# A change to a kernel

A Trainium2 kernel in raw Bass. Each change is traced through the code before it is run; then its result is given, and at the end why.

## The inputs

From the reference program:

~~~python
kernel_name = 'mk_flamingo_gated_d1_seqx_r8_6bb5d5'
~~~

The reference program's inputs, by name, type and shape:

~~~text
x: float32 [64, 128, 128]
ctx_1024: float32 [64, 77, 128]
mask_1x1xSxS2_ik0: int32 [1, 1, 128, 77]
g_xattn: float32 [1]
g_ffn: float32 [1]
L0_xattn_Wq: float32 [8, 8]
L0_xattn_Wk: float32 [8, 8]
L0_xattn_Wv: float32 [8, 8]
L0_xattn_Wo: float32 [128, 128]
L0_xattn_bo: float32 [128]
L0_ffn_shared_w1: float32 [256, 128]
L0_ffn_shared_w2: float32 [128, 256]
L0_ffn_expert_w1: float32 [8, 256, 128]
L0_ffn_expert_w2: float32 [8, 128, 256]
L0_ffn_router_w: float32 [8, 128]
L0_ffn_ln_gamma: float32 [128]
L0_ffn_ln_beta: float32 [128]
~~~

## The kernel

This version passes the check below. Parts that the changes do not touch are left out, as marked.

~~~python
import numpy as np
import concourse.bass as bass
from concourse import mybir
from contextlib import ExitStack
FP32 = mybir.dt.float32
BF16 = mybir.dt.bfloat16
I32 = mybir.dt.int32
FP32R = mybir.dt.float32r
ALU = mybir.AluOpType
ACT = mybir.ActivationFunctionType
AX = mybir.AxisListType
P = 128
B, SQ, D = 64, 128, 128
SK = 77
H = 16
HD = D // H
GH = 4
G = H // GH
GR = P // G
GK = GH * SK
SP = SK + 1
CH = 3
CR = GH * SP // CH
PIECES = 6
QB = 4
NQ = B // QB
XC = 8
QUANT = 14
E, F = 8, 256
FB = F // P
NE = E + 1
EPS = 1e-5
TOKENS = B * SQ
REGION = TOKENS + P
ROW = D + 4
NT = -(-(TOKENS // P + E - 1) // 12) * 12
LG = 384
RK = LG + 4 * 8
TOT = RK + 4 * 8
PARTS = 3
MR = P - SK
PAYS = 4
SLOTS = 6
NG = NT // 2 // SLOTS
MASKED = -1e20
BANK = 512
def ge(eng, sem, value):
    if not isinstance(value, int) or value > 0:
        eng.wait_ge(sem, value)
def build(nc, A):
    ctx = ExitStack()
    with ctx:
        def sb(name, shape, dt=FP32):
            return ctx.enter_context(nc.sbuf_tensor(name, shape, dt))
        def sem(name):
            return ctx.enter_context(nc.semaphore(name))
        PS = ctx.enter_context(nc.psum_tensor("PS", [P, 8, BANK], FP32))
        X = sb("X", [P, B, ROW])
        ctxq = sb("ctxq", [CR, 2, QB, CH, D])
        own = sb("own", [CR, CH, GR])
        ident = sb("ident", [P, P])
        identb = sb("identb", [P, P], BF16)
        ones = sb("ones", [P, P])
# ... lines 64 to 79 left out
        MT = sb("MT", [P, P])
        WVO = sb("WVO", [P, D])
# ... lines 82 to 84 left out
        tgf = sb("tgf", [P, 1])
        bo = sb("bo", [P, D])
        gamma = sb("gamma", [P, 1])
        beta = sb("beta", [P, 1])
        w1n = sb("w1n", [P, NE, FB, D])
        w2n = sb("w2n", [P, NE, F])
        wabs = sb("wabs", [P, NE, FB])
        half = sb("half", [P, NE, FB])
        nhalf = sb("nhalf", [P, NE, FB])
        wabs2 = sb("wabs2", [P, NE])
        half2 = sb("half2", [P, NE])
        nhalf2 = sb("nhalf2", [P, NE])
        rw = sb("rw", [E, D])
        carrier = sb("carrier", [P, 1])
        RWT = sb("RWT", [P, E])
        st = sb("st", [P, B, 6])
        mv = sb("mv", [P, B, 2])
        ve = sb("ve", [P, B])
        sd = sb("sd", [P, B])
        rstd = sb("rstd", [P, B])
        nmr = sb("nmr", [P, B])
        xn = sb("xn", [P, QB, D])
        hx = sb("hx", [P, QB, D])
        bo_part = sb("bo_part", [P, 3, D], BF16)
        bo_rest = sb("bo_rest", [P, D])
        bo3 = sb("bo3", [P, D], BF16)
        xT = sb("xT", [P, 2, QB * P])
        ctxp = sb("ctxp", [SK, QB, D])
        ctxT = sb("ctxT", [P, QB * SK])
        kp = sb("kp", [P, QB, SK])
        kbd = sb("kbd", [P, 2, QB, GH, SP])
        vm = sb("vm", [CR, 2, CH, G, GR])
        nm = sb("nm", [P, 2, H])
        nm_rest = sb("nm_rest", [P, H])
        nm3 = sb("nm3", [P, PARTS * H], BF16)
        shared = sb("shared", [P, 2 * G * CH * P])
        PT = shared[0:CR, :].rearrange("p (s g c) -> p s g c", s=2, g=G)
        rinv = sb("rinv", [P, P])
        oT = sb("oT", [P, P])
        lg = sb("lg", [P, B, E])
        lmax = sb("lmax", [P, B])
        eq = sb("eq", [P, QB, E])
        rank = sb("rank", [P, E])
        best = sb("best", [P, B])
        gate = sb("gate", [P, QB, E])
        zeroq = sb("zeroq", [P, QB])
        place = sb("place", [P, QB, E])
# ... lines 132 to 141 left out
        trib = sb("trib", [P, P], BF16)
        onesb = sb("onesb", [P, P], BF16)
        eqb = sb("eqb", [P, B, E], BF16)
        region0 = sb("region0", [P, NE])
# ... lines 146 to 161 left out
        xh = sb("xh", [P, 2, 2, D])
        hT = sb("hT", [P, 2, 2 * P])
        h1s = shared[:, 0:4 * F].rearrange("p (s f c) -> p s f c", s=2, f=FB)
        h1r = shared[:, 4 * F:8 * F].rearrange("p (s a f c) -> p s a f c", s=2, a=2, f=FB)
        res = sb("res", [P, SLOTS, 2, D])
        W2T = sb("W2T", [P, NE, FB, P])
        neg = sb("neg", [P, F])
        W1T = sb("W1T", [P, NE, FB, P], BF16)
        tin = sb("tin", [P, SLOTS, 2, ROW])
        rest = sb("rest", [P, 2 * P])
        hpart = sb("hpart", [P, 2, 3, 2 * P], BF16)
        x_in = [sem(f"x_in{c}") for c in range(XC)]
        qk_in, w_in, ffw_in = sem("qk_in"), sem("w_in"), sem("ffw_in")
        masks_early, qk_ready, MT_psum, MT_copied = (sem(x) for x in ("masks_early", "qk_ready", "MT_psum", "MT_copied"))
        pairs_ready, lists_ready = sem("pairs_ready"), sem("lists_ready")
        ctx_in = [sem("ctx_in0"), sem("ctx_in1")]
        ctx_zeroed = sem("ctx_zeroed")
        pool_c, dve_c = sem("pool_step"), sem("dve_step")
        consts_ready, var_ready, sd_ready, stats_ready = (sem(x) for x in ("consts_ready", "var_ready", "sd_ready", "stats_ready"))
        tanh_ready, bd_ready, wo_psum, wo_copied = (sem(x) for x in ("tanh_ready", "bd_ready", "wo_psum", "wo_copied"))
        wvo_psum, quantised, wT_psum, wT_copied = (sem(x) for x in ("wvo_psum", "quantised", "wT_psum", "wT_copied"))
        bo_ready, top_ready, gexp_ready = (sem(x) for x in ("bo_ready", "top_ready", "gexp_ready"))
        xn_ready, vm_ready = sem("xn_ready"), sem("vm_ready")
        xT_psum, xT_copied = sem("xT_psum"), sem("xT_copied")
        ctxT_psum, ctxT_copied, ctxp_in = sem("ctxT_psum"), sem("ctxT_copied"), sem("ctxp_in")
        kp_psum, kp_copied, kbd_ready = sem("kp_psum"), sem("kp_copied"), sem("kbd_ready")
        maskpad_ready = sem("maskpad_ready")
        maskT_psum, maskT_copied = sem("maskT_psum"), sem("maskT_copied")
        scores_ready, max_ready = sem("scores_ready"), sem("max_ready")
        split_step, nm_split = sem("split_step"), sem("nm_split")
        nmT_psum, moving_ready = sem("nmT_psum"), sem("moving_ready")
        shifted, exp_done = sem("shifted"), sem("exp_done")
        pv_done, o_ready, proj_done, x1_done = sem("pv_done"), sem("o_ready"), sem("proj_done"), sem("x1_done")
        x1_stats, rinv_done = sem("x1_stats"), sem("rinv_done")
        h_ready, hT_psum, hT_copied, logits_done = sem("h_ready"), sem("hT_psum"), sem("hT_copied"), sem("logits_done")
        aggregated, logits_kept = sem("aggregated"), sem("logits_kept")
        root_step = sem("root_step")
        eq_ready, ranks_psum, pos_ready, tables_ready = (sem(x) for x in ("eq_ready", "ranks_psum", "pos_ready", "tables_ready"))
        rw_psum, rw_copied = sem("rw_psum"), sem("rw_copied")
        thresholds_ready, w2_scaled = sem("thresholds_ready"), sem("w2_scaled")
        sorted_out = [sem(f"sorted_out{k}") for k in range(PAYS)]
        pads_out, carried = sem("pads_out"), sem("carried")
        tile_in = [sem(f"tile_in{k}") for k in range(SLOTS)]
        xh_ready, tileT_psum, tileT_copied, h_part, split_done = (sem(x) for x in ("xh_ready", "tileT_psum", "tileT_copied", "h_part", "split_done"))
        zs_psum, zr_psum, silu_done, y_psum, y_sum, res_ready = (sem(x) for x in ("zs_psum", "zr_psum", "silu_done", "y_psum", "y_sum", "res_ready"))
        out_done = [sem(f"out_done{k}") for k in range(SLOTS)]
        block = ctx.enter_context(nc.Block())
        N_W = 8
        FIRST = B // XC
        @block.sync
        def _(sp):
            def load_x(c):
                n = B // XC
                sp.dma_start(X[:, c * n:(c + 1) * n, 0:D],
                             A["x"][c * n:(c + 1) * n].rearrange("b q d -> q b d")).then_inc(x_in[c], 16)
            def load_ctx(q, s):
                ge(sp, vm_ready, QB * (q - 1))
                for i in range(GH):
                    row, end = i * SP, i * SP + SK
                    while row < end:
                        c = row // CR
                        stop = min(end, (c + 1) * CR)
                        k = row - i * SP
                        sp.dma_start(ctxq[row - c * CR:stop - c * CR, s, :, c, :],
                                     A["ctx"][bass.ds(q * QB, QB), k:k + stop - row].rearrange("b k d -> k b d")).then_inc(ctx_in[s], 16)
                        row = stop
            def load_ctxp(q):
                ge(sp, ctxT_psum, q)
                sp.dma_start(ctxp[:], A["ctx"][q * QB:(q + 1) * QB].rearrange("b k d -> k b d")).then_inc(ctxp_in, 16)
# ... lines 231 to 256 left out
            sp.wait_ge(pads_out, 16 * NE)
            def group(g, first=False):
                for k in range(SLOTS):
                    if not first:
                        sp.wait_ge(out_done[k], 32 * g)
                    for a in range(2):
                        row = sp.value_load(tile_row[0:1, bass.ds((g * SLOTS + k) * 2 + a, 1)], min_val=0, max_val=E * REGION)
                        sp.dma_start(tin[:, k, a, :], A["rows"][bass.ds(row, P), :]).then_inc(tile_in[k], 16)
            group(0, True)
            with sp.Fori(0, NG - 1) as gi:
                group(gi + 1)
# ... lines 268 to 270 left out
        def _(pool):
            n = [0]
            def step(ins):
                n[0] += 1
                ins.then_inc(pool_c, 1)
                pool.wait_ge(pool_c, n[0])
            def band(t, pattern, base_lo, base_hi, cm):
                step(nc.gpsimd.affine_select(out=t, in_=t, compare_op=ALU.is_ge, fill=0.0, base=base_lo,
                                             pattern=pattern, channel_multiplier=cm))
                step(nc.gpsimd.affine_select(out=t, in_=t, compare_op=ALU.is_ge, fill=0.0, base=base_hi,
                                             pattern=[[-s, c] for s, c in pattern], channel_multiplier=-cm))
            step(nc.gpsimd.memset(ident[:], 0.0))
            step(nc.gpsimd.affine_select(out=ident[:], in_=ident[:], compare_op=ALU.not_equal, fill=1.0,
                                         base=0, pattern=[[-1, P]], channel_multiplier=1))
            step(nc.gpsimd.memset(headsel[:], 1.0))
            band(headsel[:], [[-HD, H], [0, HD]], 0, HD - 1, 1)
            step(nc.gpsimd.memset(onesb[:], 1.0))
            step(nc.gpsimd.tensor_copy(identb[:], ident[:]))
            step(nc.gpsimd.memset(maskpad[:], 0.0))
            pool.sem_inc(masks_early, 1)
            step(nc.gpsimd.memset(ctxq[:], 0.0))
            pool.sem_inc(ctx_zeroed, 1)
            step(nc.gpsimd.memset(kbd[:], 0.0))
            step(nc.gpsimd.tensor_tensor(rowsel[:], headsel[:, 0:GH, 0], headsel[:, GH:2 * GH, 0], ALU.add))
            for g in (2, 3):
                step(nc.gpsimd.tensor_tensor(rowsel[:], rowsel[:], headsel[:, g * GH:(g + 1) * GH, 0], ALU.add))
            step(nc.gpsimd.memset(vm[:], 0.0))
            step(nc.gpsimd.memset(own[:], 1.0))
# ... lines 299 to 302 left out
            def expand_keys(b):
                q, j = b // QB, b % QB
                pool.wait_ge(kp_copied, q + 1)
                ge(pool, shifted, 2 * (b - 2 * QB) + 2)
                nc.gpsimd.tensor_tensor(kbd[:, q % 2, j, :, 0:SK], kp[:, j].unsqueeze(1).broadcast_to([P, GH, SK]),
                                        rowsel[:].unsqueeze(2).broadcast_to([P, GH, SK]), ALU.mult).then_inc(kbd_ready, 1)
# ... lines 309 to 314 left out
            for part_ in range(PARTS):
                step(nc.gpsimd.affine_select(out=pairs, in_=pairs, compare_op=ALU.not_equal, fill=1.0,
                                             base=-part_ * H, pattern=[[-1, H], [0, SK]], channel_multiplier=1))
            pool.sem_inc(pairs_ready, 1)
            def build_lists():
                step(nc.gpsimd.affine_select(out=trib[:], in_=onesb[:], compare_op=ALU.is_ge, fill=0.0, base=-1,
                                             pattern=[[1, P]], channel_multiplier=-1))
                for i in range(E):
                    step(nc.gpsimd.memset(rank[:, i:i + 1], float(E - i)))
                for i in range(NE):
                    step(nc.gpsimd.memset(region0[:, i:i + 1], float(i * REGION)))
                step(nc.gpsimd.iota(num_i[:], pattern=[[1, NT]], base=0, channel_multiplier=0))
                step(nc.gpsimd.tensor_copy(num[:], num_i[:]))
                step(nc.gpsimd.iota(tok_i[:], pattern=[[SQ, B]], base=0, channel_multiplier=1))
                step(nc.gpsimd.tensor_copy(X[:, :, D + 3:ROW].bitcast(I32), tok_i[:].unsqueeze(2)))
                step(nc.gpsimd.memset(padding[:], 0.0))
                step(nc.gpsimd.memset(padding[:, ROW - 1:ROW].bitcast(I32), TOKENS))
                pool.sem_inc(lists_ready, 1)
            def two_heads(t, chunk, group_):
                return bass.AP(t.tensor, t.offset, [list(t.ap[0]), [chunk + HD, CH], [group_, G], [1, 2 * HD]])
            def make_vm(b):
                q, j = b // QB, b % QB
                if j == 0:
                    pool.wait_ge(ctx_in[q % 2], 16 * PIECES * (q // 2 + 1))
                ge(pool, pv_done, b - 1)
                nc.gpsimd.tensor_tensor(two_heads(vm[:, b % 2], P, GR), two_heads(ctxq[:, q % 2, j], D, GR),
                                        two_heads(own[:], GR, 0), ALU.mult).then_inc(vm_ready, 1)
            def split_max(b):
                pool.wait_ge(max_ready, 2 * b + 2)
                ge(pool, nmT_psum, b)
                nc.gpsimd.tensor_copy(nm3[:, 0:H], nm[:, b % 2]).then_inc(split_step, 1)
                pool.wait_ge(split_step, 3 * b + 1)
                nc.gpsimd.tensor_tensor(nm_rest[:], nm[:, b % 2], nm3[:, 0:H], ALU.subtract).then_inc(split_step, 1)
                pool.wait_ge(split_step, 3 * b + 2)
                nc.gpsimd.tensor_copy(nm3[:, H:2 * H], nm_rest[:]).then_inc(split_step, 1)
                pool.wait_ge(split_step, 3 * b + 3)
                nc.gpsimd.tensor_tensor(nm3[:, 2 * H:3 * H], nm_rest[:], nm3[:, H:2 * H], ALU.subtract).then_inc(nm_split, 1)
            def root(q, part_):
                of = slice(q * QB, (q + 1) * QB)
                if part_ == 0:
                    pool.wait_ge(aggregated, QB * (q + 1))
                for k, (to, in0, in1, op) in enumerate((
                        (veq[:], mv[:, of, 1], var_scale[:], ALU.mult), (veq[:], veq[:], var_add[:], ALU.add),
                        (invq[:], veq[:], mhalf[:], ALU.pow), (sdq[:], invq[:], invq[:], ALU.mult),
                        (sdq[:], sdq[:], veq[:], ALU.mult), (sdq[:], sdq[:], mhalf[:], ALU.mult),
                        (sdq[:], sdq[:], threehalf[:], ALU.add), (X[:, of, D], invq[:], sdq[:], ALU.mult),
                        (X[:, of, D + 1], mv[:, of, 0], X[:, of, D], ALU.mult), (X[:, of, D + 1], X[:, of, D + 1], minus[:], ALU.mult))):
                    if (k >= 4) == part_:
                        nc.gpsimd.tensor_tensor(to, in0, in1, op).then_inc(root_step, 1)
                        pool.wait_ge(root_step, 10 * q + k + 1)
            def row_of(idx):
                return bass.IndirectOffsetOnAxis(ap=idx.bitcast(mybir.dt.uint32), axis=0)
            def store_rows(b):
                pool.wait_ge(pos_ready, b // QB + 1)
                nc.gpsimd.indirect_dma_start(out=A["rows"][:, :], out_offset=row_of(pos_i[:, b:b + 1]),
                                             in_=X[:, b, :], in_offset=None).then_inc(sorted_out[b % PAYS], 16)
            for b in range(B + 3):
                q, j = b // QB, b % QB
                if j == 0 and q >= 2:
                    root(q - 2, 1)
                if 1 <= b < B + 1:
                    make_vm(b - 1)
                if b >= 1 and b + QB - 1 < B:
                    expand_keys(b + QB - 1)
                if j == 3 and q >= 1:
                    root(q - 1, 0)
                if q >= 4:
                    store_rows(b - 4 * QB)
                if b < B:
                    split_max(b)
                if b == 0:
                    build_lists()
            root(NQ - 1, 0)
            root(NQ - 1, 1)
            for b in range(B - 4 * QB + 3, B):
                store_rows(b)
            def carry(n):
                pool.wait_ge(carried, n + 1)
                nc.gpsimd.tensor_tensor(carrier[:], rank[:, 0:1], rank[:, 0:1], ALU.add).then_inc(carried, 1)
            nc.gpsimd.memset(carrier[:], 0.0).then_inc(carried, 1)
            def group(g):
                for k in range(SLOTS):
                    pool.wait_ge(res_ready, g * SLOTS + k + 1)
                    carry(g * SLOTS + k)
                    for a in range(2):
                        nc.gpsimd.indirect_dma_start(out=A["out"].rearrange("b q d -> (b q) d"),
                                                     out_offset=row_of(tin[:, k, a, ROW - 1:ROW]),
                                                     in_=res[:, k, a, :], in_offset=None,
                                                     bounds_check=TOKENS - 1, oob_is_err=False).then_inc(out_done[k], 16)
            with pool.Fori(0, NG) as gi:
                group(gi)
        @block.vector
        def _(dve):
            n = [0]
            def step(ins, signal=None):
                if signal is not None:
                    ins.then_inc(signal, 1)
                    dve.wait_ge(signal, 1)
                    return
                n[0] += 1
                ins.then_inc(dve_c, 1)
                dve.wait_ge(dve_c, n[0])
            def gather_stats(lo, hi):
                for b in range(lo, hi):
                    if b % (B // XC) == 0:
                        dve.wait_ge(x_in[b // (B // XC)], 16)
                    ins = nc.vector.bn_stats(st[:, b, :], X[:, b, 0:D])
                step(ins)
                for b in range(lo, hi):
                    ins = nc.vector.bn_aggr(mv[:, b, :], st[:, b, :])
                step(ins)
            def add_eps(of, nth):
                nc.vector.tensor_scalar(ve[:, of], mv[:, of, 1], EPS, None, ALU.add).then_inc(var_ready, 1)
                dve.wait_ge(var_ready, nth)
            def scales(of, nth):
                dve.wait_ge(sd_ready, nth)
                step(nc.vector.reciprocal(rstd[:, of], sd[:, of]))
                step(nc.vector.tensor_tensor(sd[:, of], rstd[:, of], rstd[:, of], ALU.mult))
                step(nc.vector.tensor_tensor(sd[:, of], sd[:, of], ve[:, of], ALU.mult))
                step(nc.vector.tensor_scalar(sd[:, of], sd[:, of], -0.5, 1.5, ALU.mult, ALU.add))
                step(nc.vector.tensor_tensor(rstd[:, of], rstd[:, of], sd[:, of], ALU.mult))
                step(nc.vector.tensor_scalar(rstd[:, of], rstd[:, of], seen[:], None, ALU.mult))
                nc.vector.scalar_tensor_tensor(nmr[:, of], mv[:, of, 0], -1.0, rstd[:, of], ALU.mult, ALU.mult).then_inc(stats_ready, 1)
                dve.wait_ge(stats_ready, nth)
# ... lines 439 to 442 left out
            step(ins, qk_ready)
            step(nc.vector.tensor_scalar(maskneg[:], mask_i[:].unsqueeze(1).broadcast_to([P, GH, SK]), 0.0, MASKED,
                                         ALU.is_equal, ALU.mult))
            step(nc.vector.tensor_scalar(maskpad[:, MR:P], mask_i[:], 0.0, MASKED, ALU.is_equal, ALU.mult), maskpad_ready)
            step(nc.vector.tensor_reduce(seen[:], maskneg[:, 0], AX.X, ALU.max))
            step(nc.vector.tensor_scalar(seen[:], seen[:], 0.0, None, ALU.is_equal))
            gather_stats(0, FIRST)
            add_eps(slice(0, FIRST), 1)
            dve.wait_ge(MT_psum, 1)
            step(nc.vector.tensor_copy(MT[:], PS[:, 1, 0:P]), MT_copied)
            scales(slice(0, FIRST), 1)
            dve.wait_ge(w_in, 16 * N_W)
            step(nc.vector.tensor_tensor(wv_bd[:], wv8[:].unsqueeze(1).broadcast_to([P, H, HD]), headsel[:], ALU.mult))
            dve.wait_ge(tanh_ready, 1)
            step(nc.vector.tensor_scalar(bo[:], bo[:], tgx[:], None, ALU.mult), bd_ready)
            dve.wait_ge(wo_psum, 1)
            step(nc.vector.tensor_copy(woT[:], PS[:, 0, 0:P]), wo_copied)
            dve.wait_ge(wvo_psum, 1)
            step(nc.vector.tensor_scalar(WVO[:], PS[:, 0, 0:D], tgx[:], None, ALU.mult))
            dve.wait_ge(rw_psum, 1)
            step(nc.vector.tensor_copy(RWT[:], PS[:, 4, 0:E]), rw_copied)
            def split_bias():
                step(nc.vector.tensor_copy(bo_part[:, 0], bo[:]))
                step(nc.vector.tensor_tensor(bo_rest[:], bo[:], bo_part[:, 0], ALU.subtract))
                step(nc.vector.tensor_copy(bo_part[:, 1], bo_rest[:]))
                step(nc.vector.tensor_tensor(bo_rest[:], bo_rest[:], bo_part[:, 1], ALU.subtract))
                step(nc.vector.tensor_copy(bo_part[:, 2], bo_rest[:]))
                step(nc.vector.tensor_scalar(bo3[:], bo_part[:, 0], ident[:, 0:1], None, ALU.mult))
                step(nc.vector.scalar_tensor_tensor(bo3[:], bo_part[:, 1], ident[:, 1:2], bo3[:], ALU.mult, ALU.add))
                step(nc.vector.scalar_tensor_tensor(bo3[:], bo_part[:, 2], ident[:, 2:3], bo3[:], ALU.mult, ALU.add), bo_ready)
            split_bias()
            def take_max(b, u):
                dve.wait_ge(scores_ready, 2 * b + u + 1)
                ge(dve, nm_split, b - 1)
                nc.vector.tensor_reduce(nm[:, b % 2, 2 * u * GH:2 * (u + 1) * GH].rearrange("p (g i) -> p g i", g=2),
                                        PS[:, 0:2, 0:GK].rearrange("p g (i k) -> p g i k", k=SK),
                                        AX.X, ALU.max, negate=True).then_inc(max_ready, 1)
            def normalise(b):
                dve.wait_ge(pv_done, b + 1)
                nc.vector.reciprocal(rinv[:], PS[:, 7, P:2 * P]).then_inc(rinv_done, 1)
                dve.wait_ge(rinv_done, b + 1)
                ge(dve, proj_done, b)
                nc.vector.tensor_tensor(oT[:], PS[:, 7, 0:P], rinv[:], ALU.mult).then_inc(o_ready, 1)
            def residual(b):
                dve.wait_ge(proj_done, b + 1)
                xb = X[:, b, 0:D]
                nc.vector.tensor_tensor(xb, xb, PS[:, 7, 2 * P:3 * P], ALU.add).then_inc(x1_done, 1)
                dve.wait_ge(x1_done, b + 1)
                nc.vector.bn_stats(st[:, bass.ds(b, 1), :].squeeze(1), xb).then_inc(x1_stats, 1)
            def aggregate(b):
                dve.wait_ge(x1_stats, b + 1)
                nc.vector.bn_aggr(mv[:, b, :], st[:, b, :]).then_inc(aggregated, 1)
            def quad_of(q):
                return slice(q * QB, (q + 1) * QB)
            shape = [P, QB, E]
            def best_logit(q, bank):
                step(nc.vector.tensor_reduce(lmax[:, quad_of(q)], PS[:, bank, LG:RK].rearrange("p (b e) -> p b e", e=E), AX.X, ALU.max))
                nc.vector.tensor_tensor(lg[:, quad_of(q)], PS[:, bank, LG:RK].rearrange("p (b e) -> p b e", e=E),
                                        lmax[:, quad_of(q)].unsqueeze(2).broadcast_to(shape), ALU.subtract).then_inc(top_ready, 1)
                dve.wait_ge(top_ready, q + 1)
            def mark_equals(q):
                step(nc.vector.tensor_tensor(eq[:], lg[:, quad_of(q)], zeroq[:].unsqueeze(2).broadcast_to(shape), ALU.is_equal))
                step(nc.vector.tensor_tensor(eq[:], eq[:], rank[:].unsqueeze(1).broadcast_to(shape), ALU.mult))
            def choose(q):
                step(nc.vector.tensor_reduce(best[:, quad_of(q)], eq[:], AX.X, ALU.max))
                nc.vector.tensor_tensor(eqb[:, quad_of(q)], eq[:], best[:, quad_of(q)].unsqueeze(2).broadcast_to(shape),
                                        ALU.is_equal).then_inc(eq_ready, 1)
            def read_ranks(q, bank):
                dve.wait_ge(ranks_psum, q + 1)
                step(nc.vector.tensor_tensor(place[:], PS[:, bank, RK:TOT].rearrange("p (b e) -> p b e", e=E),
                                             free_row[:, q % 2].unsqueeze(1).broadcast_to(shape), ALU.add))
                step(nc.vector.tensor_tensor(free_row[:, (q + 1) % 2], PS[:, bank, TOT:TOT + E], free_row[:, q % 2], ALU.add))
            def take_place(q):
                step(nc.vector.tensor_tensor(place[:], place[:], eqb[:, quad_of(q)], ALU.mult))
                step(nc.vector.tensor_reduce(pos[:, quad_of(q)], place[:], AX.X, ALU.add))
            def finish_rows(q):
                step(nc.vector.tensor_tensor(pos_i[:, quad_of(q)], pos[:, quad_of(q)], zeroq[:], ALU.add))
                dve.wait_ge(gexp_ready, q + 1)
                step(nc.vector.tensor_reduce(topp[:, quad_of(q)], gate[:], AX.X, ALU.add))
                nc.vector.reciprocal(X[:, quad_of(q), D + 2], topp[:, quad_of(q)]).then_inc(pos_ready, 1)
                dve.wait_ge(pos_ready, q + 1)
            def sum_sizes(e):
                step(nc.vector.tensor_reduce(wabs[:, e], w1n[:, e], AX.X, ALU.add, apply_absolute_value=True))
                step(nc.vector.tensor_reduce(wabs2[:, e:e + 1], w2n[:, e], AX.X, ALU.add, apply_absolute_value=True))
            def thresholds():
                step(nc.vector.tensor_scalar(wabs[:], wabs[:], 1.0 / D, 1e-5, ALU.mult, ALU.max))
                step(nc.vector.tensor_scalar(wabs2[:], wabs2[:], 1.0 / F, 1e-5, ALU.mult, ALU.max))
                for s_, hh, nh in ((wabs, half, nhalf), (wabs2, half2, nhalf2)):
                    step(nc.vector.tensor_scalar(hh[:], s_[:], 0.5, None, ALU.mult))
                    step(nc.vector.tensor_scalar(nh[:], s_[:], -0.5, None, ALU.mult))
                step(nc.vector.tensor_scalar(wabs2[:], wabs2[:], tgf[:], None, ALU.mult), thresholds_ready)
            def mark_negative(w, nh, e):
                step(nc.vector.tensor_tensor(neg[:].rearrange("p (b d) -> p b d", b=w.shape[1]), w,
                                             nh.broadcast_to(list(w.shape)), ALU.is_lt))
            def ternary_w1(e):
                for f in range(FB):
                    ins = nc.vector.scalar_tensor_tensor(w1n[:, e, f], w1n[:, e, f], half[:, e, f:f + 1], neg[:, f * D:(f + 1) * D],
                                                         ALU.is_gt, ALU.subtract)
                step(ins)
            def ternary_w2(e):
                nc.vector.scalar_tensor_tensor(w2n[:, e], w2n[:, e], half2[:, e:e + 1], neg[:],
                                               ALU.is_gt, ALU.subtract).then_inc(quantised, 1)
                dve.wait_ge(quantised, e + 1)
            def keep_wT(e):
                dve.wait_ge(wT_psum, e + 1)
                nc.vector.tensor_copy(W1T[:, e], PS[:, 2 + 2 * (e % 2), 0:F])
                nc.vector.tensor_copy(W2T[:, e], PS[:, 3 + 2 * (e % 2), 0:F]).then_inc(wT_copied, 1)
# ... lines 550 to 599 left out
            for q, bank, copies in ((NQ - 2, 7, (3, 4)), (NQ - 1, 1, (7, 8))):
# ... lines 601 to 609 left out
                if q == NQ - 2:
                    for e in (5, 6):
                        keep_wT(e)
            step(nc.vector.tensor_tensor(counts[:], free_row[:, 0], region0[:, 0:E], ALU.subtract))
            step(nc.vector.tensor_scalar(tile_f[:], num[:], float(P), None, ALU.mult))
            step(nc.vector.tensor_tensor(cmp_k[:], counts[:].unsqueeze(2).broadcast_to([P, E, TOKENS // P]),
# ... lines 616 to 635 left out
            def normalise_tile(g, k):
                n = g * SLOTS + k
                dve.wait_ge(tile_in[k], 32 * (g + 1))
                ge(dve, tileT_psum, n - 1)
                for a in range(2):
                    ins = nc.vector.tensor_scalar(xh[:, k % 2, a], tin[:, k, a, 0:D], tin[:, k, a, D:D + 1],
                                                  tin[:, k, a, D + 1:D + 2], ALU.mult, ALU.add)
                ins.then_inc(xh_ready, 1)
# ... lines 644 to 656 left out
            def combine(g, k):
                n = g * SLOTS + k
                dve.wait_ge(y_psum, n + 1)
                y = PS[:, 4 + k % 2, :].rearrange("p (a w d) -> p a w d", a=2, w=2)
                nc.vector.tensor_tensor(res[:, k], tin[:, k, :, 0:D], y[:, :, 0], ALU.add).then_inc(y_sum, 1)
                dve.wait_ge(y_sum, n + 1)
                for a in range(2):
                    ins = nc.vector.scalar_tensor_tensor(res[:, k, a], y[:, a, 1], tin[:, k, a, D + 2:D + 3], res[:, k, a],
                                                         ALU.mult, ALU.add)
                ins.then_inc(res_ready, 1)
            normalise_tile(0, 0)
            normalise_tile(0, 1)
            split(0, 0)
            def group(g, first=False, last=False):
                for k in range(SLOTS):
                    if k < SLOTS - 2:
# ... lines 673 to 689 left out
        def _(act):
# ... lines 691 to 697 left out
            act.dma_start(gf[:], A["g_f"].unsqueeze(0).broadcast_to([P, 1])).then_inc(w_in, 16)
            act.dma_start(bo[:], A["bo"].unsqueeze(0).broadcast_to([P, D])).then_inc(w_in, 16)
            act.dma_start(gamma[:], A["gamma"].unsqueeze(1)).then_inc(w_in, 16)
            act.dma_start(beta[:], A["beta"].unsqueeze(1)).then_inc(w_in, 16)
            act.dma_start(rw[:], A["rw"][:, :]).then_inc(w_in, 16)
            def roots_of(of, nth):
                act.wait_ge(var_ready, nth)
                nc.scalar.activation(sd[:, of], ve[:, of], ACT.Sqrt).then_inc(sd_ready, 1)
            roots_of(slice(0, FIRST), 1)
            def normalised(to, b):
                return nc.scalar.activation(to[:, b % QB, :], X[:, b, 0:D], ACT.Identity, bias=nmr[:, b:b + 1], scale=rstd[:, b:b + 1])
            def make_xn(q, pair):
                if q == 2:
                    act.wait_ge(stats_ready, 2)
                if pair == 0:
                    ge(act, xT_psum, q)
                normalised(xn, QB * q + 2 * pair)
                ins = normalised(xn, QB * q + 2 * pair + 1)
                if pair == 1:
                    ins.then_inc(xn_ready, 1)
            def make_h(q, pair):
                if pair == 0:
                    act.wait_ge(root_step, 10 * q + 10)
                    ge(act, hT_psum, q)
                for b in (QB * q + 2 * pair, QB * q + 2 * pair + 1):
                    ins = nc.scalar.activation(hx[:, b % QB, :], X[:, b, 0:D], ACT.Identity, bias=X[:, b, D + 1:D + 2], scale=X[:, b, D:D + 1])
                if pair == 1:
                    ins.then_inc(h_ready, 1)
            def copy_h(q):
                act.wait_ge(hT_psum, q + 1)
                nc.scalar.activation(hq[:], PS[:, 6, :], ACT.Identity,
                                     bias=beta[:], scale=gamma[:]).then_inc(hT_copied, 1)
            def copy_xT(q):
                act.wait_ge(xT_psum, q + 1)
                ge(act, shifted, 2 * QB * (q - 1))
                nc.scalar.copy(xT[:, q % 2], PS[:, 6, :]).then_inc(xT_copied, 1)
            def copy_ctxT(q):
                act.wait_ge(ctxT_psum, q + 1)
                nc.scalar.copy(ctxT[:], PS[:, 6, 0:QB * SK]).then_inc(ctxT_copied, 1)
            def copy_kp(q):
                act.wait_ge(kp_psum, q + 1)
                ge(act, kbd_ready, QB * q)
                nc.scalar.copy(kp[:].rearrange("p j k -> p (j k)"), PS[:, 6, 0:QB * SK]).then_inc(kp_copied, 1)
            def copy_max(b):
                act.wait_ge(nmT_psum, b + 1)
                ge(act, shifted, 2 * b)
                nc.scalar.copy(moving[0:PARTS * H, :], PS[0:PARTS * H, 2, 0:P]).then_inc(moving_ready, 1)
            def exps(b, u):
                act.wait_ge(shifted, 2 * b + 2 - u)
                ge(act, pv_done, b - 1)
                nc.scalar.activation(PT[:, b % 2, 2 * u:2 * u + 2, :], PS[0:CR, 2 + 2 * u:4 + 2 * u, 0:CH * P], ACT.Exp,
                                     scale=float(1.0 / np.sqrt(HD))).then_inc(exp_done, 1)
# ... lines 750 to 763 left out
            def exp_logits(q):
                act.wait_ge(top_ready, q + 1)
                ge(act, pos_ready, q)
                nc.scalar.activation(gate[:], lg[:, q * QB:(q + 1) * QB], ACT.Exp).then_inc(gexp_ready, 1)
            def scale_w2(e):
                act.wait_ge(quantised, e + 1)
                nc.scalar.activation(w2n[:, e], w2n[:, e], ACT.Identity, scale=wabs2[:, e:e + 1]).then_inc(w2_scaled, 1)
# ... lines 771 to 806 left out
            def copy_tileT(g, k):
                n = g * SLOTS + k
                act.wait_ge(tileT_psum, n + 1)
                ge(act, split_done, n - 1)
                nc.scalar.activation(hT[:, k % 2], PS[:, 6, 0:2 * P], ACT.Identity,
                                     bias=beta[:], scale=gamma[:]).then_inc(tileT_copied, 1)
# ... lines 813 to 828 left out
            copy_tileT(0, 0)
            def group(g, last=False):
                experts = nc.values_load_multi_w_load_instructions(
                    tile_e[0:1, bass.ds(2 * SLOTS * g, 2 * SLOTS)], engines=[mybir.EngineType.Activation], min_val=0, max_val=E - 1,
                    skip_runtime_bounds_check_because="tile_e is a count of 0 or more, kept to E - 1 by a minimum")[1]
                for k in range(SLOTS):
                    if k < SLOTS - 1:
                        copy_tileT(g, k + 1)
                    elif not last:
                        copy_tileT(g + 1, 0)
                    silus(g, k, experts[2 * k:2 * k + 2])
            group(0)
            with act.Fori(0, NG - 2) as gi:
                group(gi + 1)
            group(NG - 1, last=True)
        @block.tensor
        def _(pe):
            def keep_busy(n):
                for _ in range(n):
                    nc.tensor.matmul(PS[:, 3, :], onesb[:], onesb[:].unsqueeze(1).broadcast_to([P, BANK // P, P]),
                                     start=True, stop=True)
            pe.wait_ge(masks_early, 1)
            keep_busy(6)
            pe.wait_ge(qk_ready, 1)
            nc.tensor.matmul(PS[:, 1, 0:P], wk_bd[:].rearrange("p h d -> p (h d)"),
                             wq_bd[:].rearrange("p h d -> p (h d)"), start=True, stop=True).then_inc(MT_psum, 1)
            def transpose_x(q):
                pe.wait_ge(xn_ready, q + 1)
                for j in range(QB):
                    ins = nc.tensor.transpose(PS[:, 6, j * P:(j + 1) * P], xn[:, j, :], ident[:])
                ins.then_inc(xT_psum, 1)
            def transpose_ctx(q):
                pe.wait_ge(ctxp_in, 16 * (q + 1))
                for j in range(QB):
                    ins = nc.tensor.transpose(PS[:, 6, j * SK:(j + 1) * SK], ctxp[:, j, :], ident[0:SK, 0:SK])
                ins.then_inc(ctxT_psum, 1)
            def project_keys(q):
                pe.wait_ge(ctxT_copied, q + 1)
                nc.tensor.matmul(PS[:, 6, 0:QB * SK], MT[:], ctxT[:], start=True, stop=True).then_inc(kp_psum, 1)
            def put_mask(b, u):
                ge(pe, max_ready, 2 * b + u)
                for v in range(2):
                    nc.tensor.matmul(PS[:, v, 0:GK], identb[:], maskneg[:].rearrange("p i k -> p (i k)"),
                                     start=True, stop=False)
            def scores(b, u):
                q, j = b // QB, b % QB
                if u == 0:
                    if j == 0:
                        pe.wait_ge(xT_copied, q + 1)
                    pe.wait_ge(kbd_ready, b + 1)
                for v in range(2):
                    g = 2 * u + v
                    r = slice(g * GR, (g + 1) * GR)
                    ins = nc.tensor.matmul(PS[:, v, 0:GK].rearrange("p (i k) -> p i k", k=SK), xT[r, q % 2, j * P:(j + 1) * P],
                                           kbd[r, q % 2, j, :, 0:SK], start=False, stop=True, tile_position=(g * GR, 0))
                ins.then_inc(scores_ready, 1)
            def transpose_max(b):
                pe.wait_ge(nm_split, b + 1)
                ge(pe, exp_done, 2 * b)
                nc.tensor.matmul(PS[0:PARTS * H, 2, 0:P], nm3[:], identb[:], start=True, stop=True).then_inc(nmT_psum, 1)
            def scores_of_pairs(b, u):
                q, j = b // QB, b % QB
                ge(pe, exp_done, 2 * b - u)
                for c in range(CH):
                    for g in (2 * u, 2 * u + 1):
                        r = slice(g * GR, (g + 1) * GR)
                        nc.tensor.matmul(PS[0:CR, 2 + g, c * P:(c + 1) * P],
                                         kbd[r, q % 2, j].rearrange("p i k -> p (i k)")[:, c * CR:(c + 1) * CR],
                                         xT[r, q % 2, j * P:(j + 1) * P], start=c == 0, stop=False,
                                         tile_position=(g * GR, 0), skip_group_check=True)
            def shift(b, u):
                pe.wait_ge(moving_ready, b + 1)
                if b == 0:
                    pe.wait_ge(pairs_ready, 1)
                    pe.wait_ge(maskT_copied, 1)
                for g in (2 * u, 2 * u + 1):
                    for c in range(CH):
                        ins = nc.tensor.matmul(PS[0:CR, 2 + g, c * P:(c + 1) * P],
                                               pairsel[:, g].rearrange("p i k -> p (i k)")[:, c * CR:(c + 1) * CR],
                                               moving[:], start=False, stop=c == CH - 1, skip_group_check=True)
                ins.then_inc(shifted, 1)
            def weigh(b):
# ... lines 911 to 918 left out
                            ins = nc.tensor.matmul(PS[g * GR:(g + 1) * GR, 7, col:col + P], w[:, c, :] if col else w[:, c, g, :],
                                                   PT[:, b % 2, g, c * P:(c + 1) * P], start=c == 0, stop=c == CH - 1,
                                                   tile_position=(0, g * GR))
                ins.then_inc(pv_done, 1)
            def rank_rows(q, bank):
                pe.wait_ge(eq_ready, q + 1)
                of = [eqb[:, q * QB + i] for i in range(QB)]
                for i in range(QB - 1):
                    n = QB - 1 - i
                    nc.tensor.matmul(PS[:, bank, RK + (i + 1) * E:TOT].rearrange("p (b e) -> p b e", e=E), onesb[:],
                                     of[i].unsqueeze(1).broadcast_to([P, n, E]), start=i == 0, stop=False,
                                     skip_group_check=True)
                nc.tensor.matmul(PS[:, bank, RK:TOT], trib[:], eqb[:, q * QB:(q + 1) * QB].rearrange("p b e -> p (b e)"),
                                 start=False, stop=True, skip_group_check=True)
                for i in range(QB):
                    ins = nc.tensor.matmul(PS[:, bank, TOT:TOT + E], onesb[:], of[i], start=i == 0, stop=i == QB - 1,
                                           skip_group_check=True)
                return ins
            def project(b, logits_of=None, ranks_of=None):
                pe.wait_ge(o_ready, b + 1)
                ge(pe, x1_done, b)
                if b == 0:
                    pe.wait_ge(bo_ready, 1)
                nc.tensor.matmul(PS[:, 7, 2 * P:2 * P + D], oT[:], WVO[:], start=True, stop=False)
                ins = nc.tensor.matmul(PS[:, 7, 2 * P:2 * P + D], onesb[:], bo3[:], start=False, stop=True)
                if logits_of is not None:
                    ins = logits()
                if ranks_of is not None:
                    rank_rows(ranks_of, 7).then_inc(ranks_psum, 1)
                ins.then_inc(proj_done, 1)
            def transpose_h(q):
                pe.wait_ge(h_ready, q + 1)
                for j in range(QB):
                    ins = nc.tensor.transpose(PS[:, 6, j * P:(j + 1) * P], hx[:, j, :], ident[:])
                ins.then_inc(hT_psum, 1)
            def logits(bank=7):
                for j in range(QB):
                    ins = nc.tensor.matmul(PS[:, bank, LG + j * E:LG + (j + 1) * E],
                                           hq[:, j * P:(j + 1) * P], RWT[:], start=True, stop=True)
                return ins
            def misc_free(b):
                q, j = b // QB, b % QB
                if j == 0 and q + 1 < NQ:
                    pe.wait_ge(kp_copied, q + 2)
                if j == 1 and q + 1 < NQ:
                    pe.wait_ge(xT_copied, q + 2)
                if j == 2 and q + 2 < NQ:
                    pe.wait_ge(ctxT_copied, q + 3)
                if j == 3 and q >= 2:
                    pe.wait_ge(hT_copied, q - 1)
            def misc(b):
                q, j = b // QB, b % QB
                if b > 0:
                    misc_free(b - 1)
                if j == 0 and q + 1 < NQ:
                    project_keys(q + 1)
                if j == 1 and q + 1 < NQ:
                    transpose_x(q + 1)
                if j == 2 and q + 2 < NQ:
                    transpose_ctx(q + 2)
                if j == 3 and q >= 2:
                    transpose_h(q - 2)
            pe.wait_ge(maskpad_ready, 1)
            nc.tensor.matmul(PS[:, 5, 0:P], maskpad[:], identb[:], start=True, stop=True).then_inc(maskT_psum, 1)
            transpose_ctx(0)
            pe.wait_ge(MT_copied, 1)
# ... lines 985 to 988 left out
            keep_busy(4)
            pe.wait_ge(bd_ready, 1)
            nc.tensor.transpose(PS[:, 0, 0:P], wo_sb[:], ident[:]).then_inc(wo_psum, 1)
            pe.wait_ge(wo_copied, 1)
            nc.tensor.matmul(PS[:, 0, 0:P], wv_bd[:].rearrange("p h d -> p (h d)"), woT[:],
                             start=True, stop=True).then_inc(wvo_psum, 1)
            nc.tensor.transpose(PS[:, 4, 0:E], rw[:], ident[0:E, 0:E]).then_inc(rw_psum, 1)
            pe.wait_ge(rw_copied, 1)
            pe.wait_ge(xT_copied, 1)
# ... lines 998 to 1000 left out
            for t in range(B + 3):
# ... lines 1002 to 1007 left out
                if t >= 3:
                    q, j = t // QB - 3, t % QB
                    project(t - 3, q if q >= 0 and j == 0 else None, q if q >= 0 and j == 2 else None)
                if t < B:
                    misc(t)
# ... lines 1013 to 1023 left out
            def transpose_weights(e):
                if e == 0:
                    pe.wait_ge(exp_done, 2 * B)
                    pe.wait_ge(w2_scaled, NE)
                if e >= 2:
                    pe.wait_ge(wT_copied, e - 1)
                for f in range(FB):
                    nc.tensor.transpose(PS[:, 2 + 2 * (e % 2), f * P:(f + 1) * P], w1n[:, e, f, :], ident[:])
                for f in range(FB):
                    ins = nc.tensor.transpose(PS[:, 3 + 2 * (e % 2), f * P:(f + 1) * P],
                                              w2n[:, e, f * P:(f + 1) * P], ident[:])
                ins.then_inc(wT_psum, 1)
            misc_free(B - 1)
# ... lines 1037 to 1040 left out
            pe.wait_ge(x1_done, B)
            pe.wait_ge(top_ready, NQ - 2)
            logits(7).then_inc(logits_done, 1)
            for e in (3, 4):
# ... lines 1045 to 1054 left out
            def load_experts(first_tile, n):
                return nc.values_load_multi_w_load_instructions(
                    tile_e[0:1, bass.ds(first_tile, n)], engines=[mybir.EngineType.PE], min_val=0, max_val=E - 1,
                    skip_runtime_bounds_check_because="tile_e is a count of 0 or more, kept to E - 1 by a minimum")[1]
            def transpose_tile(g, k):
                n = g * SLOTS + k
                pe.wait_ge(xh_ready, n + 1)
                ge(pe, tileT_copied, n)
                for a in range(2):
                    ins = nc.tensor.transpose(PS[:, 6, a * P:(a + 1) * P], xh[:, k % 2, a], ident[:])
                ins.then_inc(tileT_psum, 1)
            def first_layer(g, k, experts):
# ... lines 1067 to 1099 left out
            transpose_tile(0, 0)
            def group(g, first=False, last=False):
                experts = load_experts(0, 2 * SLOTS) if first else load_experts(2 * SLOTS * g - 4, 2 * SLOTS + 4)
                if not first:
# ... lines 1104 to 1119 left out
NAMES = {"x": "x", "ctx": "ctx_1024", "mask": "mask_1x1xSxS2_ik0", "g_x": "g_xattn", "g_f": "g_ffn",
# ... lines 1121 to 1123 left out
def kernel(**inputs):
# ... lines 1125 to 1128 left out
    for short, name in NAMES.items():
        a = np.ascontiguousarray(inputs[name])
        arrays[f"in_{short}"] = a
        args[short] = nc.dram_tensor(f"in_{short}", a.shape, mybir.dt.from_np(a.dtype), kind="ExternalInput").ap()
    args["out"] = nc.dram_tensor("out", (B, SQ, D), FP32, kind="ExternalOutput").ap()
    args["rows"] = nc.dram_tensor("rows", (E * REGION + P, ROW), FP32, kind="Internal").ap()
# ... lines 1135 to 1138 left out
~~~

## The check

Each version is built for the chip and then run in the instruction-level simulator with its race detector on. The run must end, and the outputs must be finite and agree with the reference within bounds. A version can fail by a data race, a semaphore race, a deadlock, NaN or inf, wrong values, a read of memory that it has not written, or a refusal by the build. The simulator fills memory that was never written with NaN and refuses most reads of bytes that still belong to an earlier tile.

## Change 1, to the kernel above

~~~diff
--- before.py
+++ after.py
@@ -105,9 +105,6 @@
         nmr = sb("nmr", [P, B])
         xn = sb("xn", [P, QB, D])
         hx = sb("hx", [P, QB, D])
-        bo_part = sb("bo_part", [P, 3, D], BF16)
-        bo_rest = sb("bo_rest", [P, D])
-        bo3 = sb("bo3", [P, D], BF16)
         xT = sb("xT", [P, 2, QB * P])
         ctxp = sb("ctxp", [SK, QB, D])
         ctxT = sb("ctxT", [P, QB * SK])
@@ -180,7 +177,7 @@
         consts_ready, var_ready, sd_ready, stats_ready = (sem(x) for x in ("consts_ready", "var_ready", "sd_ready", "stats_ready"))
         tanh_ready, bd_ready, wo_psum, wo_copied = (sem(x) for x in ("tanh_ready", "bd_ready", "wo_psum", "wo_copied"))
         wvo_psum, quantised, wT_psum, wT_copied = (sem(x) for x in ("wvo_psum", "quantised", "wT_psum", "wT_copied"))
-        bo_ready, top_ready, gexp_ready = (sem(x) for x in ("bo_ready", "top_ready", "gexp_ready"))
+        top_ready, gexp_ready = sem("top_ready"), sem("gexp_ready")
         xn_ready, vm_ready = sem("xn_ready"), sem("vm_ready")
         xT_psum, xT_copied = sem("xT_psum"), sem("xT_copied")
         ctxT_psum, ctxT_copied, ctxp_in = sem("ctxT_psum"), sem("ctxT_copied"), sem("ctxp_in")
@@ -192,6 +189,7 @@
         nmT_psum, moving_ready = sem("nmT_psum"), sem("moving_ready")
         shifted, exp_done = sem("shifted"), sem("exp_done")
         pv_done, o_ready, proj_done, x1_done = sem("pv_done"), sem("o_ready"), sem("proj_done"), sem("x1_done")
+        bias_added = sem("bias_added")
         x1_stats, rinv_done = sem("x1_stats"), sem("rinv_done")
         h_ready, hT_psum, hT_copied, logits_done = sem("h_ready"), sem("hT_psum"), sem("hT_copied"), sem("logits_done")
         aggregated, logits_kept = sem("aggregated"), sem("logits_kept")
@@ -339,6 +337,11 @@
                 ge(pool, pv_done, b - 1)
                 nc.gpsimd.tensor_tensor(two_heads(vm[:, b % 2], P, GR), two_heads(ctxq[:, q % 2, j], D, GR),
                                         two_heads(own[:], GR, 0), ALU.mult).then_inc(vm_ready, 1)
+            def add_bias(b):
+                if b == 0:
+                    pool.wait_ge(bd_ready, 1)
+                pool.wait_ge(xn_ready, b // QB + 1)
+                nc.gpsimd.tensor_tensor(X[:, b, 0:D], X[:, b, 0:D], bo[:], ALU.add).then_inc(bias_added, 1)
             def split_max(b):
                 pool.wait_ge(max_ready, 2 * b + 2)
                 ge(pool, nmT_psum, b)
@@ -381,6 +384,7 @@
                 if q >= 4:
                     store_rows(b - 4 * QB)
                 if b < B:
+                    add_bias(b)
                     split_max(b)
                 if b == 0:
                     build_lists()
@@ -461,16 +465,6 @@
             step(nc.vector.tensor_scalar(WVO[:], PS[:, 0, 0:D], tgx[:], None, ALU.mult))
             dve.wait_ge(rw_psum, 1)
             step(nc.vector.tensor_copy(RWT[:], PS[:, 4, 0:E]), rw_copied)
-            def split_bias():
-                step(nc.vector.tensor_copy(bo_part[:, 0], bo[:]))
-                step(nc.vector.tensor_tensor(bo_rest[:], bo[:], bo_part[:, 0], ALU.subtract))
-                step(nc.vector.tensor_copy(bo_part[:, 1], bo_rest[:]))
-                step(nc.vector.tensor_tensor(bo_rest[:], bo_rest[:], bo_part[:, 1], ALU.subtract))
-                step(nc.vector.tensor_copy(bo_part[:, 2], bo_rest[:]))
-                step(nc.vector.tensor_scalar(bo3[:], bo_part[:, 0], ident[:, 0:1], None, ALU.mult))
-                step(nc.vector.scalar_tensor_tensor(bo3[:], bo_part[:, 1], ident[:, 1:2], bo3[:], ALU.mult, ALU.add))
-                step(nc.vector.scalar_tensor_tensor(bo3[:], bo_part[:, 2], ident[:, 2:3], bo3[:], ALU.mult, ALU.add), bo_ready)
-            split_bias()
             def take_max(b, u):
                 dve.wait_ge(scores_ready, 2 * b + u + 1)
                 ge(dve, nm_split, b - 1)
@@ -485,6 +479,7 @@
                 nc.vector.tensor_tensor(oT[:], PS[:, 7, 0:P], rinv[:], ALU.mult).then_inc(o_ready, 1)
             def residual(b):
                 dve.wait_ge(proj_done, b + 1)
+                dve.wait_ge(bias_added, b + 1)
                 xb = X[:, b, 0:D]
                 nc.vector.tensor_tensor(xb, xb, PS[:, 7, 2 * P:3 * P], ALU.add).then_inc(x1_done, 1)
                 dve.wait_ge(x1_done, b + 1)
@@ -937,10 +932,7 @@
             def project(b, logits_of=None, ranks_of=None):
                 pe.wait_ge(o_ready, b + 1)
                 ge(pe, x1_done, b)
-                if b == 0:
-                    pe.wait_ge(bo_ready, 1)
-                nc.tensor.matmul(PS[:, 7, 2 * P:2 * P + D], oT[:], WVO[:], start=True, stop=False)
-                ins = nc.tensor.matmul(PS[:, 7, 2 * P:2 * P + D], onesb[:], bo3[:], start=False, stop=True)
+                ins = nc.tensor.matmul(PS[:, 7, 2 * P:2 * P + D], oT[:], WVO[:], start=True, stop=True)
                 if logits_of is not None:
                     ins = logits()
                 if ranks_of is not None:
~~~

### Trace

1. The diff, hunk by hunk.
- Hunk 1 drops the SBUF tensors `bo_part`, `bo_rest` and `bo3`.
- Hunk 2 drops semaphore `bo_ready`; `top_ready` and `gexp_ready` stay.
- Hunk 3 adds semaphore `bias_added`.
- Hunk 4 adds `add_bias(b)` on GpSimd: it reads and writes `X[:, b, 0:D]`, reads `bo`, waits on `bd_ready` and `xn_ready`, and increments `bias_added`.
- Hunk 5 calls it before `split_max(b)` for b = 0..63.
- Hunk 6 removes `split_bias` from VectorE.
- Hunk 7 adds a wait on `bias_added` in `residual`.
- Hunk 8 removes the wait on `bo_ready` and the second matmul of `project` into bank 7, columns 256..383. The first matmul gets `stop=True`.

2. Names and space. The printed users of `bo_part`, `bo_rest`, `bo3` and `bo_ready` all go with the diff. SBUF shrinks by 768 + 512 + 256 bytes per partition, and the semaphore count is unchanged: one leaves, one arrives. No space limit is approached.

3. Operand legality. `X[:, b, 0:D]` and `bo[:]` are both fp32, [128, 128], in SBUF, starting at partition 0. GpSimd touches no PSUM here. The in-place add reads and writes the same element positions, and each core works on its own 16 partitions, so no partition crosses cores.

4. Who writes `bo` before the first `add_bias`? ScalarE's queue loads it with an increment of `w_in`. VectorE waits `w_in` at 16 * 8, then runs `step(nc.vector.tensor_scalar(bo[:], bo[:], tgx[:], ...), bd_ready)`. GpSimd waits `bd_ready` at 1 when b == 0, and later calls follow on the same queue. `bo` has no later printed writer. The value is the scaled bias, as `split_bias` used, so the factor `tgx` is not lost.

5. Does the in-place add overtake ScalarE's read of the raw x? `make_xn(q, pair)` reads X for slots 4q..4q+3 and increments `xn_ready` on the last of the four activations. ScalarE is a strict FIFO, so that completion covers the earlier three.
- b = 0..3 wait for 1, which covers slots 0..3.
- b = 4 waits for 2.
- b = 30 has q = 7 and waits for 8, covering slots 28..31.
- b = 63 waits for 16, covering 60..63.
The index `b // QB + 1` matches each quad exactly.

6. Does it overtake VectorE's first `bn_stats`? `gather_stats(0, FIRST)` covers slots 0..7. Its `step` calls wait for completion before `scales` raises `stats_ready` to 1. The ScalarE wait for value 1 is in the part left out. However, `normalised` consumes `nmr` and `rstd`, which only that chain produces. For q = 2, `make_xn` itself waits `stats_ready` at 2, and the calls for later q follow on the same queue. The second gather's call is left out; the printed wait and the data it supplies place it before these reads. Hence `xn_ready` at 3 follows the statistics of slot 8, and slot 63 likewise. The load of x is ordered too, because VectorE waits `x_in` before those statistics.

7. Does the add collide with `residual`, which also writes `X[:, b, 0:D]`? `residual(b)` now has `dve.wait_ge(bias_added, b + 1)`. The increments come from one queue, one per b, in order. Between `add_bias(b)` and `add_bias(b + 1)`, `split_max(b)` waits `max_ready` and its own split steps. Could count b + 1 be met by a later add? The (b + 1)th increment is `add_bias(b)` in queue order. There is also a dependency path: `moving_ready` for b needs `nmT_psum`, which needs `nm_split` at b + 1, issued behind `add_bias(b)`. The explicit wait closes the ordering without relying on that path.

8. Other accesses to X on GpSimd. `root` writes columns D and D + 1. `build_lists` writes column D + 3. The add covers columns 0..127 only, so the bytes are disjoint. `store_rows(b - 16)` at iteration b reads whole rows of an older slot, while `add_bias(b)` writes slot b: at b = 16 these are 0 and 16, at b = 63 they are 47 and 63. For the stored slot, `pos_ready` follows its residual and its statistics, so the bias is already in the row.

9. Can the new waits deadlock? At b = 0, GpSimd waits `bd_ready`. VectorE raises it before any `take_max`, and `split_max(0)` already had to wait for `take_max(0)`, so the new wait asks for nothing later. The producers VectorE needs, `headsel` and `masks_early`, precede the loop. `build_lists` still comes after `split_max(0)`.
At b = 4, `xn_ready` must reach 2. `scores(4, 0)` waits `xT_copied` at 2, which needs `transpose_x(1)`, which waits `xn_ready` at 2. TensorE issues `transpose_x(1)` in `misc(1)`. So `split_max(4)` required the same progress already. The question is whether `make_xn(1)` depends on GpSimd work behind `add_bias(4)`. It waits `xT_psum` at 1, from quad 0, so no. At q = 15, value 16 is needed by the scores of b = 60 as well. No cycle forms.
`residual(b)` waits on GpSimd's iteration b, which step 7 shows is upstream of the projection of b.

10. What did the removed `bo_ready` wait protect besides `bo3`? `project(0)` reads `WVO` and `oT` and writes bank 7. `WVO` is written by a VectorE `step` that completes before the copy raising `rw_copied`, and TensorE has `pe.wait_ge(rw_copied, 1)` before its loop. `oT` is ordered by `o_ready`. `onesb` and `identb` precede `masks_early`. Banks 0 and 4 are read during setup before `rw_copied`. Nothing printed loses its only wait.

11. Bank 7 after the shortened group. The matmul keeps `start=True`, so its columns are overwritten, and the Trainium skill's page "PSUM — Partial Sum Buffer" says that flag clears bits, not data. The `start` position relative to `weigh`, `logits` and `rank_rows` is unchanged. `ins` now names the projection matmul and still carries `proj_done`, or `logits()` does. With `ranks_of`, `rank_rows` gets its own increment while `proj_done` stays on the projection. `ge(pe, x1_done, b)` still keeps TensorE off the columns until `residual(b - 1)` has read them.

12. Values. Before: x + (o·WVO + bo in three bf16 parts). After: (x + bo) + o·WVO. The attention input `xn` is made from raw x by step 5, and the second statistics run on the sum after `residual`. The bias reaches each row once, fully masked rows included. Only fp32 rounding differs; a router near-tie could move, but no printed line makes that likely.

13. Weighing. No certain or possible fault was found. The riskiest new access is the in-place write of `X[:, b, 0:D]` against ScalarE's normalising read, closed by `pool.wait_ge(xn_ready, b // QB + 1)`. Its far side is closed by `dve.wait_ge(bias_added, b + 1)`. Remaining doubt lies in omitted lines and rounding. The forecast is that the check passes.

Verdict before the run: it passes the check (chance of passing: 90 in 100).

### Result

The version passed the check.

## Why change 1 passed

A near version deadlocked:

~~~text
DeadlockException: Deadlock detected!
simulate(): machine quiescent with 52 timeline(s) still parked — deadlock:
  core 0 I-12084: parked on SemWait { wait: SyncWait { sync_type: semaphore, id: 164, ant_name: Some("h_ready"), wait_mode: sem_ge_imm, wait_value: Some(16), wait_reg: None }, receive_overhead_ns: 29 }
  core 0 I-209: parked on SemWait { wait: SyncWait { sync_type: semaphore, id: 174, ant_name: Some("tables_ready"), wait_mode: sem_ge_imm, wait_value: Some(1), wait_reg: None }, receive_overhead_ns: 0 }
  core 0 I-2452: parked on SemWait { wait: SyncWait { sync_type: semaphore, id: 150, ant_name: Some("max_ready"), wait_mode: s
~~~

From that version to this one:

~~~diff
--- before.py
+++ after.py
@@ -386,5 +386,5 @@
                 if b < B:
                     add_bias(b)
-                split_max(b)
+                    split_max(b)
                 if b == 0:
                     build_lists()
~~~

The new call `add_bias(b)` shares the guard `if b < B:` with `split_max(b)`, inside a loop that runs `for b in range(B + 3)`, so b reaches 66. The edit could most easily break there. In this version both calls stay under the guard, so `split_max` runs for b = 0..63.

In the near version `split_max(b)` stands outside. At b = 64 it waits for `max_ready` at 2 * 64 + 2 = 130. `take_max` increments it twice per slot, 128 in all. That matches the message's instruction I-2452, parked on `max_ready`; its value is cut off. GpSimd stops there and never reaches `root(NQ - 1, 0)` and `root(NQ - 1, 1)` after the loop. `make_h(15, 0)` needs `root_step` at 160, so `h_ready` stays at 15 and I-12084 waits for 16. The wait for `tables_ready` (I-209) is likely downstream of that.

The rule comes from the code: a wait must not exceed the increments its producer makes. The add itself is ordered by `pool.wait_ge(bd_ready, 1)`, by `pool.wait_ge(xn_ready, b // QB + 1)` after ScalarE's read, and by `dve.wait_ge(bias_added, b + 1)` before the residual.

On a chip. No chip run of this version is shown, and a pass in the simulator leaves that open.

The trace in hindsight. The forecast was right. Steps 5 and 7 decided it, with both sides of the in-place add closed by printed waits. Step 9 tested deadlock at b = 0, b = 4 and q = 15, but did not run the trips b = 64..66, where `if b < B:` keeps `add_bias` and `split_max` from running. Step 6 rested partly on left-out lines, the first `stats_ready` wait and the second gather. The result settles its ordering doubt in the simulator, and step 12's rounding doubt for the inputs tested.

To carry over. When a call is added beside another under a guard in a loop that runs past the data, take the trips after the last slot and compare each wait value with the total its producer ever increments.
